# A change to a kernel

A Trainium2 kernel in raw Bass. Each change is traced through the code before it is run; then its result is given, and at the end why.

## The inputs

From the reference program:

~~~python
kernel_name = 'mk_cond_seq_d2_seqx_r2_ed7e4c'
~~~

The reference program's inputs, by name, type and shape:

~~~text
x: float32 [128, 128, 1024]
itok_B_1_2: int32 [128]
L0_cond_W_down: float32 [3, 1024, 512]
L0_cond_b_down: float32 [3, 512]
L0_cond_W_up: float32 [3, 512, 1024]
L0_cond_b_up: float32 [3, 1024]
L0_cond_gamma: float32 [3, 1024]
L0_cond_beta: float32 [3, 1024]
L1_cond_W_down: float32 [3, 1024, 512]
L1_cond_b_down: float32 [3, 512]
L1_cond_W_up: float32 [3, 512, 1024]
L1_cond_b_up: float32 [3, 1024]
L1_cond_ln_w: float32 [3, 1024]
L1_cond_ln_b: float32 [3, 1024]
~~~

## The kernel

This version passes the check below. Parts that the changes do not touch are left out, as marked.

~~~python
import concourse.bass as bass
import numpy as np
from concourse import mybir
from contextlib import ExitStack
NB = 128
H = 1024
K = 512
NP = NB // 2 + 1
NSLOT = 2 * NP
NPH = 2 * NP
XB = 6
M = 6
EPS = 1e-5
class Pair:
    def __init__(self, c, j=None):
        self.c, self.j = c, j
    def __add__(self, d):
        return Pair(self.c + d, self.j)
    def exists(self):
        return self.j is not None or 0 <= self.c < NPH
    def first(self):
        return self.j is None and self.c == 0
    def last(self):
        return self.j is None and self.c == NPH - 1
    def layer(self):
        return int(self.c >= NP)
    def times(self, per, plus=0):
        n = per * self.c + plus
        return n if self.j is None else self.j * (per * M) + n
    def slot(self, e):
        return 2 * (self.c % (XB // 2)) + e
    def lap(self, n):
        k = self.c // n + 1
        return k if self.j is None else self.j * (M // n) + k
def routed_adapters(nc, x, xB, itok, Wd, bd, Wu, bu, ga, be, out):
    fp32 = mybir.dt.float32
    fp32r = mybir.dt.float32r
    i32 = mybir.dt.int32
    ALU = mybir.AluOpType
    ACT = mybir.ActivationFunctionType
    ctx = ExitStack()
    with ctx:
        def sb(name, shape, dt=fp32):
            return ctx.enter_context(nc.sbuf_tensor(name, shape, dt))
        def pb(name, shape):
            return ctx.enter_context(nc.psum_tensor(name, shape, fp32))
        def sem(name):
            return ctx.enter_context(nc.semaphore(name))
# ... lines 49 to 55 left out
        cbd = sb("cbd", [128, K])
        cbu = sb("cbu", [128, H])
# ... lines 58 to 80 left out
        c_first = sb("c_first", [1, 1], i32)
        c_q = sb("c_q", [1, NPH + 2], i32)
        c_new = sb("c_new", [1, NPH + 1], i32)
        c_near = sb("c_near", [1, NPH + 2], i32)
        c_far = sb("c_far", [1, NPH + 2], i32)
        rf, tf, kf, rq = (xt[:, 0, (NB + 1) * n:(NB + 1) * (n + 1)] for n in range(4))
        less, z0, z1 = (xt[:, 1, NB * n:NB * (n + 1)] for n in range(3))
        m0, m1, oneh = (xt[:, 2, NSLOT * n:NSLOT * (n + 1)] for n in range(3))
        pD = [pb("pD0", [128, K]), pb("pD1", [128, K])]
        bX = [pb("bX0", [128, K]), pb("bX1", [128, K])]
        bZ = pb("bZ", [128, K])
# ... lines 92 to 96 left out
        io = xt[:, 5, 0:NSLOT + 1].bitcast(i32)
        htok = nc.dram_tensor("htok", [2, 128, K], fp32).ap()
        mid = nc.dram_tensor("mid", [NSLOT, 128, H], fp32).ap()
        s_it, s_io, s_id, s_p, s_first, s_oh, s_pc, s_ctl, s_far = (sem(n) for n in (
            "s_it", "s_io", "s_id", "s_p", "s_first", "s_oh", "s_pc", "s_ctl", "s_far"))
        s_rd0 = [sem(f"s_rd0{k}") for k in range(4)]
        s_rd = sem("s_rd")
        s_ru = sem("s_ru")
        f_rd = sem("f_rd")
        f_ru = sem("f_ru")
        s_bd = sem("s_bd")
        s_bu = sem("s_bu")
        s_gb = sem("s_gb")
        s_bz = sem("s_bz")
        s_cb = sem("s_cb")
        s_cg = sem("s_cg")
        s_seen = sem("s_seen")
        s_alone = sem("s_alone")
        s_zero = sem("s_zero")
        s_bits = sem("s_bits")
        s_wdh = sem("s_wdh")
        s_wdl = sem("s_wdl")
        s_wd = [sem(f"s_wd{k}") for k in range(2)]
        s_wuh = sem("s_wuh")
        s_wul = sem("s_wul")
        s_wu = [sem(f"s_wu{k}") for k in range(2)]
        s_sub = sem("s_sub")
        s_xq = [sem(f"s_xq{k}") for k in range(2)]
        s_x = [sem(f"s_x{k}") for k in range(XB)]
# ... lines 126 to 129 left out
        s_sd = sem("s_sd")
# ... lines 131 to 152 left out
        def count(eng, s, p, per, plus):
            if p.exists():
                eng.wait_ge(s, p.times(per, plus))
        def steps(eng, body, low, high, ahead, behind):
            for first in (behind, NP + 5):
                for c in range(low, first):
                    body(Pair(c))
                turns = (first // NP * NP + NP - ahead - first) // M
                with eng.Fori(0, turns) as j:
                    for m in range(M):
                        body(Pair(first + m, j))
                low = first + M * turns
            for c in range(low, high):
                body(Pair(c))
        def halves(begin, end):
            def body(i):
                end(i + -1)
                begin(i)
            return body
        def plain_steps(eng, body, low, high):
            for c in range(low, M):
                body(Pair(c))
# ... lines 175 to 180 left out
        def blocks_landed(eng, p, e):
            if p.layer() == 0:
                eng.wait_ge(s_xq[e], p.times(16, 16))
            else:
                eng.wait_ge(s_xq[e], p.times(64, 64 - 48 * NP))
        def turned(eng, p, e):
            eng.wait_ge(s_T, p.times(2, e + 1 - 2 * NP))
        def when(eng, flags, p, do):
            if p.exists() and not p.first():
                with eng.If(eng.value_load(flags[0:1, bass.ds(p.times(1), 1)], min_val=0, max_val=1) == 1):
                    do(p)
        def when_new(eng, p, do):
            if p.first():
                do(p)
            else:
                when(eng, c_new, p, do)
        class Phases:
            def __init__(self, eng, name, begun=0):
                self.eng = eng
                self.reg = eng.alloc_register(name)
                eng.reg_mov(self.reg, begun)
            def next(self):
                before = self.eng.snap(self.reg)
                self.eng.reg_add(self.reg, self.reg, 1)
                return before
        def fetch_down(eng, row, c):
            eng.wait_ge(f_rd, c + 1)
            eng.dma_start(rwd[:, :, :].rearrange("p k n -> p (k n)"), Wd[row, :, :].rearrange("a p n -> (a p) n"))\
               .then_inc(s_rd, 16)
        def fetch_up(eng, row, c):
            eng.wait_ge(f_ru, c + 1)
            eng.dma_start(rwu[:, :, :, :, :].rearrange("p g c n k -> p (g c n k)"),
                          Wu[row, :, :].rearrange("a p n -> (a p) n")).then_inc(s_ru, 16)
# ... lines 214 to 217 left out
        def _(eng):
# ... lines 219 to 221 left out
            def adapter(p):
                return bass.ds(eng.value_load(c_q[0:1, bass.ds(p.times(1), 1)], min_val=0, max_val=5), 1)
# ... lines 224 to 230 left out
            def up_biases(p):
                row = adapter(p)
                count(eng, s_sz, p + -1, 1, 1)
                eng.dma_start(cbu[:, :], bu[row, :].broadcast_to([128, H])).then_inc(s_bu, 16)
# ... lines 235 to 239 left out
            def load_blocks(p, e):
                if not p.exists():
                    return
                if p.layer() == 0:
                    o = item(p, e)
                    count(eng, s_xl, p + -1, 2, e + 1)
                    eng.dma_start(xq[:, e, :, :].rearrange("p b n -> p (b n)"),
                                  xB[bass.ds(o, 1), :, :].rearrange("a p n -> (a p) n")).then_inc(s_xq[e], 16)
                else:
                    o = p.times(2, e - 2 * NP)
                    if (p + -1).layer() == 0:
                        count(eng, s_xl, p + -1, 2, e + 1)
                    else:
                        turned(eng, p + -1, e)
                    for a in range(4):
                        eng.dma_start(xq[32 * a:32 * a + 32, e, :, :],
                                      mid[bass.ds(o, 1), :, 256 * a:256 * a + 256]
                                      .rearrange("a (b j) n -> (a j) b n", j=32)).then_inc(s_xq[e], 16)
            def load_rows(p, e):
                if p.exists():
                    k = p.slot(e)
                    o = item(p, e) if p.layer() == 0 else p.times(2, e - 2 * NP)
                    if (p + -3).exists():
                        eng.wait_ge(s_st[k], (p + -3).lap(3) * 16)
                    eng.dma_start(xt[:, k, :], (x if p.layer() == 0 else mid)[bass.ds(o, 1), :, :]
                                  .rearrange("a p n -> (a p) n")).then_inc(s_x[k], 16)
# ... lines 266 to 277 left out
            def store(p, e):
                if p.last():
                    store_last(p, e)
                elif p.exists():
                    k = p.slot(e)
                    o = p.times(2, e) if p.layer() == 0 else item(p, e)
                    if p.layer() == 1 and e == 1:
                        eng.wait_ge(s_st[p.slot(0)], p.lap(3) * 16)
                        eng.sem_inc(s_alone, 1)
                    count(eng, s_o, p, 2, e + 1)
                    eng.dma_start((mid if p.layer() == 0 else out)[bass.ds(o, 1), :, :].rearrange("a p n -> (a p) n"),
                                  xt[:, k, :]).then_inc(s_st[k], 16)
            def store_h(p, e):
                if p.exists():
                    if (p + -1).exists():
                        eng.wait_ge(s_hq[e], (p + -1).times(64, 64))
                        eng.sem_inc(s_alone, 1)
                    count(eng, s_hg, p, 2, e + 1)
                    eng.dma_start(htok[e, :, :], hg[:, e, :]).then_inc(s_hs[e], 16)
            def load_h(p, e):
                if p.exists():
                    count(eng, s_H, p + -1, 2, e + 1)
                    eng.sem_inc(s_alone, 1)
                    eng.wait_ge(s_hs[e], p.times(16, 16))
                    for a in range(4):
                        eng.dma_start(hq[32 * a:32 * a + 32, e, :, :],
                                      htok[e, :, 128 * a:128 * a + 128].rearrange("(b j) n -> j b n", j=32))\
                           .then_inc(s_hq[e], 16)
            eng.wait_ge(s_first, 1)
            row = bass.ds(eng.value_load(c_first[0:1, 0:1], min_val=0, max_val=2), 1)
            eng.dma_start(cbd[:, :], bd[row, :].broadcast_to([128, K])).then_inc(s_bd, 16)
            eng.wait_ge(f_rd, 1)
            for q in range(4):
                eng.dma_start(rwd[:, 2 * q:2 * q + 2, :].rearrange("p k n -> p (k n)"),
                              Wd[row, :, 2 * K * q:2 * K * q + 2 * K].rearrange("a p n -> (a p) n")).then_inc(s_rd0[q], 16)
            eng.wait_ge(s_ctl, 1)
            def step(i):
                u, v, w, z = i + -3, i + -1, i + -2, i + -4
                load_h(v, 0)
                store_h(v, 1)
                load_blocks(i + 1, 1)
                load_h(v, 1)
                if not (i + 1).first():
                    when_new(eng, i + 1, down_bias)
                load_rows(w, 0)
                load_rows(w, 1)
                store(z, 0)
                store_h(i, 0)
                load_blocks(i + 2, 0)
                store(z, 1)
                when_new(eng, u, gains)
                if i.first():
                    up_biases(i)
                if not v.first():
                    when_new(eng, v, up_biases)
            steps(eng, step, -1, NPH + 4, 2, 6)
            for k in range(4):
                p = Pair(NPH - 3 + k // 2)
                eng.wait_ge(s_st[p.slot(k % 2)], p.lap(3) * 16)
# ... lines 337 to 339 left out
        def _(eng):
            eng.iota(io[:, 0:NSLOT], pattern=[[1, NSLOT]], base=0, channel_multiplier=0).then_inc(s_io, 1)
            eng.iota(io[:, NSLOT:NSLOT + 1], pattern=[[1, 1]], base=0, channel_multiplier=1).then_inc(s_io, 1)
            eng.memset(mhalf[:, :], -0.5).then_inc(s_id, 1)
            eng.memset(rooth[:, :], float(H) ** 0.5).then_inc(s_id, 1)
            eng.memset(zero[:, :], 0.0).then_inc(s_zero, 1)
            eng.wait_ge(s_id, 2)
            eng.wait_ge(s_ctl, 1)
            pg = Phases(eng, "pl_gb")
            def take_gb(p):
                eng.wait_ge(s_gb, pg.next() * 32 + 32)
                eng.sem_inc(s_seen, 1)
            def norm(p):
# ... lines 353 to 360 left out
            def norm_last(p, e):
                n = 2 * (p.c % 2) + e
                count(eng, s_var, p, 1, e + 1)
                eng.tensor_tensor(rstd[:, n:n + 1], var[:, n:n + 1], mhalf[:, 0:1], ALU.pow).then_inc(s_rs, 1)
                count(eng, s_rs, p, 2, 2 * e + 1)
                eng.tensor_tensor(rstd[:, n:n + 1], rstd[:, n:n + 1], rooth[:, 0:1], ALU.mult).then_inc(s_rs, 1)
            def shift(p, e):
                if p.exists():
                    k = p.slot(e)
                    count(eng, s_z, p, 2, e + 1)
                    eng.tensor_tensor(xt[:, k, :], xt[:, k, :], cgb[:, 1, :], ALU.add).then_inc(s_o, 1)
            def sums(p):
                if p.exists():
                    a1, a2 = hT[:, 0, 0:256], hT[:, 0, 256:512]
                    b1, b2 = hT[:, 1, 0:256], hT[:, 1, 256:512]
                    count(eng, s_hl, p + -1, 4, 3)
                    count(eng, s_H, p, 2, 2)
                    eng.tensor_tensor(cs[:, 0, :], b1, b2, ALU.add).then_inc(s_S, 1)
                    count(eng, s_S, p, 4, 1)
                    eng.tensor_tensor(cs[:, 1, :], cs[:, 0, :], a1, ALU.subtract).then_inc(s_S, 1)
                    eng.tensor_tensor(cs[:, 2, :], a1, b1, ALU.subtract).then_inc(s_S, 1)
                    count(eng, s_S, p, 4, 2)
                    eng.tensor_tensor(cs[:, 3, :], a2, cs[:, 1, :], ALU.subtract).then_inc(s_S, 1)
            def step(i):
                w, z = i + -2, i + -4
                sums(w)
                if z.exists():
                    when_new(eng, z, take_gb)
                    eng.sem_inc(s_cg, 1)
                if z.last():
                    norm_last(z, 0)
                    norm_last(z, 1)
                else:
                    norm(z)
                    shift(z, 0)
                    shift(z, 1)
            plain_steps(eng, step, 0, NPH + 4)
        @block.tensor
        def _(eng):
            eng.wait_ge(s_zero, 1)
            for bank in pD:
                last = eng.matmul(bank[:, :], zero[:, 0:128], zero[:, 0:K], start=True, stop=True)
            last.then_inc(s_bits, 1)
            eng.wait_ge(s_oh, 2)
            eng.matmul(pC[0:1, 0:NSLOT], jf[:, :], oneh[:, :], start=True, stop=True)
            eng.matmul(pC[0:1, NSLOT:2 * NSLOT], rf[:, NB:NB + 1], oneh[:, :], start=False, stop=True,
                       skip_group_check=True).then_inc(s_pc, 1)
            for bank in bX + [bZ]:
                last = eng.matmul(bank[:, :], zero[:, 0:128], zero[:, 0:K], start=True, stop=True)
            last.then_inc(s_bits, 1)
            def down(i, e, q):
                if i.exists():
# ... lines 413 to 421 left out
                    if e == 1:
                        last.then_inc(s_Db, 1)
                    elif q == 3:
                        last.then_inc(s_Da, 1)
            def product(u, n, left, bank, start=False):
                if u.exists():
                    count(eng, s_wu[n // 4], u, 1, 1)
                    for c in range(2):
                        for m, (a, w) in enumerate(((hh, wuh), (hh, wul), (hl, wuh))):
                            last = eng.matmul(bank[:, :], a[:, left, 128 * c:128 * c + 128], w[:, n, c, :],
                                              start=(start and c == 0 and m == 0), stop=(c == 1 and m == 2),
                                              skip_group_check=True)
                    last.then_inc(s_P, 1)
            def step(i):
                u = i + -3
                X = bX[u.c % 2]
                count(eng, s_hl, u, 4, 1)
                count(eng, s_sx, u, 1, 1)
                product(u, 0, 0, X)
                down(i, 0, 0)
                count(eng, s_hl, u, 4, 2)
                count(eng, s_sz, u, 1, 1)
                product(u, 1, 1, bZ)
                down(i, 0, 1)
                count(eng, s_v, u, 7, 1)
                product(u, 2, 2, X)
                down(i, 0, 2)
                count(eng, s_hl, u, 4, 3)
                count(eng, s_v, u, 7, 2)
                product(u, 3, 4, bZ)
                down(i, 0, 3)
                count(eng, s_v, u, 7, 3)
                product(u, 4, 3, X)
                down(i, 1, 0)
                count(eng, s_hl, u, 4, 4)
                count(eng, s_v, u, 7, 4)
                product(u, 5, 5, bZ, True)
                down(i, 1, 1)
                count(eng, s_v, u, 7, 5)
                product(u, 6, 6, X)
                down(i, 1, 2)
                down(i, 1, 3)
            plain_steps(eng, step, 0, NPH + 3)
        @block.scalar
        def _(eng):
            eng.wait_ge(s_id, 2)
            eng.activation(gelu_set[:, :], mhalf[:, :], ACT.Gelu)
            eng.wait_ge(s_ctl, 1)
            eng.wait_ge(s_far, 1)
            fd = Phases(eng, "ac_fd", 1)
            fu = Phases(eng, "ac_fu", 1)
            pd = [Phases(eng, f"ac_pd{g}") for g in range(2)]
            pg = [Phases(eng, f"ac_pu{g}") for g in range(2)]
            def adapter(p):
                return bass.ds(eng.value_load(c_q[0:1, bass.ds(p.times(1), 1)], min_val=0, max_val=5), 1)
            def load_down(p):
                fetch_down(eng, adapter(p), fd.next())
            def load_up(p):
                fetch_up(eng, adapter(p), fu.next())
            def high_wd(p, c, q):
                count(eng, s_Db, p + -1, 4, q + 1)
                if p.first():
                    eng.wait_ge(s_rd0[q], 16)
                else:
                    eng.wait_ge(s_rd, c * 16)
                eng.activation(wdh[:, 2 * q:2 * q + 2, :], rwd[:, 2 * q:2 * q + 2, :], ACT.Copy).then_inc(s_wdh, 1)
            def take_wd_0(p):
                c = pd[0].next()
                high_wd(p, c, 0)
                high_wd(p, c, 1)
                eng.wait_ge(s_bd, c * 16 + 16)
                eng.sem_inc(s_seen, 1)
            def take_wd_1(p):
                c = pd[1].next()
                high_wd(p, c, 2)
                high_wd(p, c, 3)
            def high_wu(n, block):
                eng.activation(wuh[:, n, :, :], block, ACT.Copy).then_inc(s_wuh, 1)
            def take_wu_0(p):
                c = pg[0].next()
                count(eng, s_P, p + -1, 7, 4)
                eng.wait_ge(s_ru, c * 16 + 16)
                high_wu(0, b11)
                eng.wait_ge(s_sub, c * 4 + 1)
                high_wu(1, b12)
                eng.wait_ge(s_sub, c * 4 + 2)
                high_wu(2, t2)
                high_wu(3, b22)
            def take_wu_2(p):
                c = pg[1].next()
                eng.wait_ge(s_sub, c * 4 + 4)
                count(eng, s_P, p + -1, 7, 7)
                high_wu(4, b11)
                high_wu(5, b21)
                high_wu(6, t4)
            def high_x(p, e):
                if p.exists():
                    if p.layer() == 0:
                        blocks_landed(eng, p, e)
                        src = xq[:, e, :, :].rearrange("p b n -> p (b n)")
                    else:
                        turned(eng, p, e)
                        src = xT[:, :]
                    if e == 0:
                        count(eng, s_Da, p + -1, 1, 1)
                    else:
                        count(eng, s_Db, p + -1, 4, 4)
                    eng.activation(xh[:, e, :], src, ACT.Copy).then_inc(s_xh, 1)
            def gelu(p, e):
                if p.exists():
                    if e == 0:
                        count(eng, s_Da, p, 1, 1)
                    else:
                        count(eng, s_Db, p, 4, 4)
                    if (p + -1).exists():
                        eng.wait_ge(s_hs[e], (p + -1).times(16, 16))
                    eng.activation(hg[:, e, :], pD[e][:, :], ACT.Gelu).then_inc(s_hg, 1)
            def seed_d(p, e):
                if p.exists():
                    if p.first():
                        eng.wait_ge(s_bits, 1)
                    count(eng, s_hg, p + -1, 2, e + 1)
                    eng.activation(pD[e][:, :], cbd[:, :], ACT.Copy).then_inc(s_sd, 1)
            def seed_x(p):
                if p.exists():
                    if p.first():
                        eng.wait_ge(s_bits, 2)
                    count(eng, s_cb, p, 1, 1)
                    count(eng, s_v, p + -2, 7, 7)
                    eng.activation(bX[p.c % 2][:, :], cbu[:, 0:K], ACT.Copy).then_inc(s_sx, 1)
            def seed_z(p):
                if p.exists():
                    if p.first():
                        eng.wait_ge(s_bits, 2)
                    count(eng, s_cb, p, 1, 1)
                    count(eng, s_v, p + -1, 7, 6)
                    eng.activation(bZ[:, :], cbu[:, K:H], ACT.Copy).then_inc(s_sz, 1)
            def high_h(w, g):
                u = w + -1
                if w.exists():
                    count(eng, s_P, u, 7, 2 * g + 1)
                    if g == 0:
                        count(eng, s_H, w, 2, 1)
                        dst, src = hh[:, 0, :], hT[:, 0, 0:256]
                    elif g == 3:
                        count(eng, s_H, w, 2, 2)
                        dst, src = hh[:, 5:7, :], hT[:, :, 256:512]
                    else:
                        count(eng, s_S, w, 4, 2 * g)
                        dst, src = hh[:, 2 * g - 1:2 * g + 1, :], cs[:, 2 * g - 2:2 * g, :]
                    eng.activation(dst, src, ACT.Copy).then_inc(s_hh, 1)
            def square(u, e, m):
                if u.exists():
                    b = u.c % 2
                    n = 2 * b + e
                    k = 2 * e + m
                    if m == 0:
                        count(eng, s_nm, u, 2, e + 1)
                    count(eng, s_sq, u, 4, k)
                    eng.activation(junk[:, :], xt[:, u.slot(e), K * m:K * m + K], ACT.Square, bias=nmean[:, n:n + 1],
                                   accum_out=ssq[:, b, m, e:e + 1]).then_inc(s_sq, 1)
            def normal(p, e):
                if p.exists() and not p.last():
                    n, k = 2 * (p.c % 2) + e, p.slot(e)
                    count(eng, s_rs, p, 2, 2)
                    count(eng, s_n, p, 2, e + 1)
                    eng.activation(xt[:, k, :], xt[:, k, :], ACT.Copy, scale=rstd[:, n:n + 1]).then_inc(s_z, 1)
            def begin(i):
                when_new(eng, i, take_wd_1)
                high_x(i, 1)
                gelu(i + -1, 1)
                seed_d(i, 1)
                high_h(i + -2, 0)
                if i.first():
                    fetch_up(eng, adapter(i), 0)
                when_new(eng, i + -3, take_wu_2)
                if i.j is None and i.c == 2:
                    take_wu_0(Pair(0))
                when(eng, c_near, i + -2, load_up)
                when(eng, c_far, i, load_up)
                when(eng, c_near, i + 1, load_down)
                when(eng, c_far, i + 2, load_down)
            def end(i):
                u, w = i + -3, i + -2
                high_h(w, 1)
                normal(u + -1, 0)
                high_x(i + 1, 0)
                gelu(i, 0)
                high_h(w, 2)
                when(eng, c_new, w, take_wu_0)
                when_new(eng, i + 1, take_wd_0)
                seed_d(i + 1, 0)
                normal(u + -1, 1)
                seed_x(w)
                seed_z(w)
                square(u, 0, 0)
                square(u, 0, 1)
                high_h(w, 3)
                square(u, 1, 0)
                square(u, 1, 1)
            steps(eng, halves(begin, end), -1, NPH + 5, 0, 5)
        @block.vector
        def _(eng):
            chain = [0]
            def link(ins):
                chain[0] += 1
                ins.then_inc(s_p, 1)
                eng.wait_ge(s_p, chain[0])
            n0, n1, par0, par1, own, pos, edge = (ct[:, n:n + 1] for n in range(7))
            eng.sem_inc(f_rd, 1)
            eng.sem_inc(f_ru, 1)
            eng.wait_ge(s_it, 32)
            eng.wait_ge(s_io, 2)
            eng.tensor_copy(jf[:, :], io[:, NSLOT:NSLOT + 1]).then_inc(s_oh, 1)
            link(eng.tensor_scalar(tf[:, :], it[:, :], 0.0, 3.0, ALU.is_lt, ALU.mult))
            link(eng.tensor_tensor(tf[:, :], tf[:, :], it[:, :], ALU.add))
            link(eng.tensor_scalar(rf[:, :], tf[:, :], 0.0, 2.0, ALU.max, ALU.min))
            eng.tensor_copy(c_first[:, :], rf[0:1, 0:1]).then_inc(s_first, 1)
            link(eng.tensor_scalar(rq[:, :], rf[:, :], rf[:, 0:1], None, ALU.subtract))
            link(eng.tensor_scalar(tf[:, :], rq[:, :], 0.0, 3.0, ALU.is_lt, ALU.mult))
# ... lines 642 to 657 left out
            link(eng.tensor_copy(ct[:, 2:4], ci[:, :]))
            eng.tensor_scalar(m0[:, :], io[:, 0:NSLOT], n0, par0, ALU.is_ge, ALU.mult).then_inc(s_p, 1)
            chain[0] += 1
            link(eng.tensor_scalar(edge, n1, n0, par0, ALU.add, ALU.add))
            eng.tensor_tensor(m0[:, :], io[:, 0:NSLOT], m0[:, :], ALU.subtract).then_inc(s_p, 1)
            chain[0] += 1
            link(eng.tensor_scalar(m1[:, :], io[:, 0:NSLOT], edge, par1, ALU.is_ge, ALU.mult))
            link(eng.tensor_tensor(m0[:, :], m0[:, :], m1[:, :], ALU.subtract))
            eng.tensor_scalar(oneh[:, :], m0[:, :], float(NB - 1), pos, ALU.min, ALU.is_equal).then_inc(s_oh, 1)
            eng.wait_ge(s_pc, 1)
            heads = pC[0:1, NSLOT:2 * NSLOT].rearrange("p (n two) -> p n two", two=2)[:, :, 0]
            eng.tensor_copy(c_ord[:, :], pC[0:1, 0:NSLOT])
# ... lines 670 to 672 left out
            link(eng.tensor_scalar(c_q[:, NP:NPH], heads, 3.0, None, ALU.add))
            eng.tensor_tensor(c_new[:, 1:NPH], c_q[:, 1:NPH], c_q[:, 0:NPH - 1], ALU.not_equal).then_inc(s_ctl, 1)
            eng.wait_ge(s_ctl, 1)
            eng.memset(c_near[:, 0:1], 0)
            eng.memset(c_near[:, NPH:NPH + 2], 0)
            eng.memset(c_far[:, NPH:NPH + 2], 0)
            eng.tensor_tensor(c_near[:, 1:2], c_new[:, 1:2], c_new[:, 0:1], ALU.min)
            link(eng.tensor_tensor(c_near[:, 2:NPH], c_new[:, 1:NPH - 1], c_new[:, 0:NPH - 2], ALU.max))
            link(eng.tensor_tensor(c_near[:, 2:NPH], c_near[:, 2:NPH], c_new[:, 2:NPH], ALU.min))
            eng.tensor_tensor(c_far[:, 0:NPH], c_new[:, 0:NPH], c_near[:, 0:NPH], ALU.subtract).then_inc(s_far, 1)
            eng.wait_ge(s_far, 1)
            pd = [Phases(eng, f"ve_pd{g}") for g in range(2)]
            pt = Phases(eng, "ve_pt")
            pg = [Phases(eng, f"ve_pu{g}") for g in range(2)]
            def low_wd(c, q):
                eng.wait_ge(s_wdh, c * 4 + (q + 1))
                s = slice(2 * q, 2 * q + 2)
                eng.tensor_tensor(wdl[:, s, :], rwd[:, s, :], wdh[:, s, :].bitcast(fp32), ALU.subtract)\
                   .then_inc(s_wdl, 1)
            def take_wd_0(p):
                c = pd[0].next()
                low_wd(c, 0)
                low_wd(c, 1)
                eng.wait_ge(s_wdl, c * 4 + 2)
                eng.sem_inc(s_seen, 1)
            def take_wd_1(p):
                c = pd[1].next()
                low_wd(c, 2)
                low_wd(c, 3)
                eng.wait_ge(s_wdl, c * 4 + 4)
                eng.sem_inc(f_rd, 1)
            def low_wu(c, n, block):
                eng.wait_ge(s_wuh, c + (n + 1))
                eng.tensor_tensor(wul[:, n, :, :], block, wuh[:, n, :, :].bitcast(fp32), ALU.subtract)\
                   .then_inc(s_wul, 1)
            def factors(p):
                c = pt.next()
                eng.wait_ge(s_ru, c * 16 + 16)
                eng.tensor_tensor(b12, b12, b11, ALU.subtract).then_inc(s_sub, 1)
                eng.wait_ge(s_sub, c * 4 + 1)
                eng.tensor_tensor(t2, b22, b12, ALU.subtract).then_inc(s_sub, 1)
                eng.wait_ge(s_sub, c * 4 + 2)
                eng.tensor_tensor(t4, b21, t2, ALU.subtract).then_inc(s_sub, 1)
            def take_wu_0(p):
                c = pg[0].next()
                eng.wait_ge(s_bu, c * 16 + 16)
                eng.tensor_tensor(cbu[:, K:H], cbu[:, K:H], cbu[:, 0:K], ALU.subtract).then_inc(s_bz, 1)
                low_wu(c * 7, 0, b11)
                low_wu(c * 7, 1, b12)
                low_wu(c * 7, 2, t2)
                low_wu(c * 7, 3, b22)
                eng.wait_ge(s_wul, c * 7 + 1)
                eng.tensor_tensor(b11, t2, b11, ALU.subtract).then_inc(s_sub, 1)
                eng.wait_ge(s_wul, c * 7 + 4)
                eng.sem_inc(s_seen, 1)
                eng.wait_ge(s_bz, c + 1)
                eng.sem_inc(s_seen, 1)
            def take_wu_2(p):
                c = pg[1].next()
                low_wu(c * 7, 4, b11)
                low_wu(c * 7, 5, b21)
                low_wu(c * 7, 6, t4)
                eng.wait_ge(s_wul, c * 7 + 7)
                eng.sem_inc(f_ru, 1)
            def ready(p, s):
                if p.exists():
                    eng.sem_inc(s, 1)
            def transpose_x(p, e):
                if p.exists() and p.layer() == 1:
                    blocks_landed(eng, p, e)
                    if e == 0:
                        count(eng, s_xl, p + -1, 2, 2)
                    else:
                        count(eng, s_xl, p, 2, 1)
                    eng.transpose(xT[:, :].rearrange("p (k b j) -> p k b j", b=4, j=32),
                                  xq[:, e, :, :].rearrange("p b (k i) -> p k b i", i=32)).then_inc(s_T, 1)
            def low_x(p, e):
                if p.exists():
                    src = xT[:, :] if p.layer() == 1 else xq[:, e, :, :].rearrange("p b n -> p (b n)")
                    count(eng, s_xh, p, 2, e + 1)
                    eng.tensor_tensor(xl[:, e, :], src, xh[:, e, :].bitcast(fp32), ALU.subtract).then_inc(s_xl, 1)
            def transpose_h(p, e):
                if p.exists():
                    eng.wait_ge(s_hq[e], p.times(64, 64))
                    count(eng, s_S, p + -1, 4, 4)
                    count(eng, s_hl, p + -1, 4, 4)
                    eng.transpose(hT[:, e, :].rearrange("p (k b j) -> p k b j", b=4, j=32),
                                  hq[:, e, :, :].rearrange("p b (k i) -> p k b i", i=32)).then_inc(s_H, 1)
            def low_h(w, g):
                if w.exists():
                    if g == 0:
                        blocks, src = hl[:, 0, :], hT[:, 0, 0:256]
                        high = hh[:, 0, :]
                    elif g == 3:
                        blocks, src, high = hl[:, 5:7, :], hT[:, :, 256:512], hh[:, 5:7, :]
                    else:
                        n = 2 * g - 1
                        blocks, high = hl[:, n:n + 2, :], hh[:, n:n + 2, :]
                        src = cs[:, n - 1:n + 1, :]
                    count(eng, s_hh, w, 4, g + 1)
                    eng.tensor_tensor(blocks, src, high.bitcast(fp32), ALU.subtract).then_inc(s_hl, 1)
            def half(u, e, n):
                return xt[:, u.slot(e), K * n:K * n + K]
            def onto(u, n, bank, e, m):
                if u.exists():
                    if n < 3:
                        eng.wait_ge(s_x[u.slot(e)], u.lap(3) * 16)
                    count(eng, s_P, u, 7, n)
                    eng.tensor_tensor(half(u, e, m), bank[:, :], half(u, e, m), ALU.add).then_inc(s_v, 1)
            def last_onto(u, n, bank, e, m, after):
                if u.exists():
                    b = u.c % 2
                    if after is not None:
                        count(eng, s_v, u, 7, after)
                    count(eng, s_P, u, 7, n)
                    eng.scalar_tensor_tensor(out=half(u, e, m), in0=bank[:, :], scalar=1.0, in1=half(u, e, m),
                                             op0=ALU.mult, op1=ALU.add,
                                             accum_out=ys[:, b, 2 * e + m:2 * e + m + 1]).then_inc(s_v, 1)
            def mean(u, e, n):
                if u.exists():
                    b = u.c % 2
                    count(eng, s_v, u, 7, n)
                    eng.tensor_scalar(nmean[:, 2 * b + e:2 * b + e + 1], ys[:, b, 2 * e:2 * e + 1],
                                      ys[:, b, 2 * e + 1:2 * e + 2], -1.0 / H, ALU.add, ALU.mult).then_inc(s_nm, 1)
            def variance(u):
                if u.exists():
                    b = u.c % 2
                    count(eng, s_sq, u, 4, 4)
                    eng.scalar_tensor_tensor(out=var[:, 2 * b:2 * b + 2], in0=ssq[:, b, 0, :], scalar=H * EPS,
                                             in1=ssq[:, b, 1, :], op0=ALU.add, op1=ALU.add).then_inc(s_var, 1)
            def scale(u, e):
                if u.exists():
                    n, k = 2 * (u.c % 2) + e, u.slot(e)
                    count(eng, s_sq, u, 4, 2 * e + 2)
                    count(eng, s_cg, u, 1, 1)
                    eng.scalar_tensor_tensor(out=xt[:, k, :], in0=xt[:, k, :], scalar=nmean[:, n:n + 1],
                                             in1=cgb[:, 0, :], op0=ALU.add, op1=ALU.mult).then_inc(s_n, 1)
# ... lines 810 to 814 left out
            def finish(u, e):
                n, k = 2 * (u.c % 2) + e, u.slot(e)
                count(eng, s_n, u, 2, e + 1)
                count(eng, s_rs, u, 2, 2 * e + 2)
                for m in range(2):
                    h = slice(K * m, K * m + K)
                    eng.scalar_tensor_tensor(out=xt[:, k, h], in0=xt[:, k, h], scalar=rstd[:, n:n + 1],
                                             in1=cgb[:, 1, h], op0=ALU.mult, op1=ALU.add).then_inc(s_f, 1)
            def last_rows(u):
                variance_last(u, 0)
                scale(u, 0)
                variance_last(u, 1)
                finish(u, 0)
                scale(u, 1)
                finish(u, 1)
            def begin(i):
                u, w = i + -3, i + -2
                transpose_h(w, 0)
                transpose_h(w, 1)
                when_new(eng, i, take_wd_1)
                ready(i, s_wd[1])
                onto(u, 1, bX[u.c % 2], 0, 0)
                low_x(i, 1)
                onto(u, 2, bZ, 1, 1)
                low_h(w, 0)
                if i.j is None and i.c == 2:
                    take_wu_0(Pair(0))
            def end(i):
                u, w = i + -3, i + -2
                X = bX[u.c % 2]
                if (u + -1).last():
                    last_rows(u + -1)
                    return
                if u.last():
                    variance(u + -1)
                onto(u, 3, X, 0, 1)
                when_new(eng, u, take_wu_2)
                ready(u, s_wu[1])
                when(eng, c_near, w, factors)
                if not u.last():
                    variance(u + -1)
                scale(u + -1, 0)
                scale(u + -1, 1)
                low_h(w, 1)
                last_onto(u, 4, bZ, 0, 1, 3)
                transpose_x(i + 1, 0)
                last_onto(u, 5, X, 1, 1, 2)
                low_x(i + 1, 0)
                last_onto(u, 6, bZ, 0, 0, 1)
                mean(u, 0, 6)
                when(eng, c_new, w, take_wu_0)
                ready(w, s_cb)
                ready(w, s_wu[0])
                transpose_x(i + 1, 1)
                when(eng, c_far, i + -1, factors)
                when_new(eng, i + 1, take_wd_0)
                ready(i + 1, s_wd[0])
                low_h(w, 2)
                last_onto(u, 7, X, 1, 0, None)
                mean(u, 1, 7)
                low_h(w, 3)
                if i.j is None and i.c == 1:
                    factors(Pair(0))
            steps(eng, halves(begin, end), -1, NPH + 5, 0, 5)
_OUT = ((NB, 128, H), "float32")
def kernel(x, itok_B_1_2, L0_cond_W_down, L0_cond_b_down, L0_cond_W_up, L0_cond_b_up, L0_cond_gamma, L0_cond_beta,
           L1_cond_W_down, L1_cond_b_down, L1_cond_W_up, L1_cond_b_up, L1_cond_ln_w, L1_cond_ln_b):
# ... lines 882 to 898 left out
    for name, a in given.items():
        a = np.ascontiguousarray(a)
        arrays[f"in_{name}"] = a
        args.append(nc.dram_tensor(f"in_{name}", a.shape, mybir.dt.from_np(a.dtype), kind="ExternalInput").ap())
    out = nc.dram_tensor("out_0", _OUT[0], mybir.dt.from_np(np.dtype(_OUT[1])), kind="ExternalOutput").ap()
# ... lines 904 to 907 left out
~~~

## The check

Each version is built for the chip and then run in the instruction-level simulator with its race detector on. The run must end, and the outputs must be finite and agree with the reference within bounds. A version can fail by a data race, a semaphore race, a deadlock, NaN or inf, wrong values, a read of memory that it has not written, or a refusal by the build. The simulator fills memory that was never written with NaN and refuses most reads of bytes that still belong to an earlier tile.

## Change 1, to the kernel above

~~~diff
--- before.py
+++ after.py
@@ -81,8 +81,8 @@
         c_first = sb("c_first", [1, 1], i32)
         c_q = sb("c_q", [1, NPH + 2], i32)
         c_new = sb("c_new", [1, NPH + 1], i32)
-        c_near = sb("c_near", [1, NPH + 2], i32)
-        c_far = sb("c_far", [1, NPH + 2], i32)
+        c_near = sb("c_near", [1, NPH], i32)
+        c_kind = sb("c_kind", [1, NPH + 2], i32)
         rf, tf, kf, rq = (xt[:, 0, (NB + 1) * n:(NB + 1) * (n + 1)] for n in range(4))
         less, z0, z1 = (xt[:, 1, NB * n:NB * (n + 1)] for n in range(3))
         m0, m1, oneh = (xt[:, 2, NSLOT * n:NSLOT * (n + 1)] for n in range(3))
@@ -97,8 +97,8 @@
         io = xt[:, 5, 0:NSLOT + 1].bitcast(i32)
         htok = nc.dram_tensor("htok", [2, 128, K], fp32).ap()
         mid = nc.dram_tensor("mid", [NSLOT, 128, H], fp32).ap()
-        s_it, s_io, s_id, s_p, s_first, s_oh, s_pc, s_ctl, s_far = (sem(n) for n in (
-            "s_it", "s_io", "s_id", "s_p", "s_first", "s_oh", "s_pc", "s_ctl", "s_far"))
+        s_it, s_io, s_id, s_p, s_first, s_oh, s_pc, s_ctl, s_kind = (sem(n) for n in (
+            "s_it", "s_io", "s_id", "s_p", "s_first", "s_oh", "s_pc", "s_ctl", "s_kind"))
         s_rd0 = [sem(f"s_rd0{k}") for k in range(4)]
         s_rd = sem("s_rd")
         s_ru = sem("s_ru")
@@ -119,7 +119,7 @@
         s_wd = [sem(f"s_wd{k}") for k in range(2)]
         s_wuh = sem("s_wuh")
         s_wul = sem("s_wul")
-        s_wu = [sem(f"s_wu{k}") for k in range(2)]
+        s_wu = [sem(f"s_wu{k}") for k in range(3)]
         s_sub = sem("s_sub")
         s_xq = [sem(f"s_xq{k}") for k in range(2)]
         s_x = [sem(f"s_x{k}") for k in range(XB)]
@@ -185,15 +185,27 @@
                 eng.wait_ge(s_xq[e], p.times(64, 64 - 48 * NP))
         def turned(eng, p, e):
             eng.wait_ge(s_T, p.times(2, e + 1 - 2 * NP))
-        def when(eng, flags, p, do):
-            if p.exists() and not p.first():
-                with eng.If(eng.value_load(flags[0:1, bass.ds(p.times(1), 1)], min_val=0, max_val=1) == 1):
+        class Kinds:
+            def __init__(self, eng, name):
+                self.eng = eng
+                self.regs = [eng.alloc_register(f"{name}{k}") for k in range(M)]
+            def read(self, p):
+                if p.exists():
+                    self.eng.reg_load(self.regs[p.c % M], c_kind[0:1, bass.ds(p.times(1), 1)])
+            def when_far(self, p, do):
+                if p.exists() and not p.first():
+                    with self.eng.If(self.eng.snap(self.regs[p.c % M]) == 1):
+                        do(p)
+            def when_near(self, p, do):
+                if p.exists() and not p.first():
+                    with self.eng.If(self.eng.snap(self.regs[p.c % M]) == 2):
+                        do(p)
+            def when_new(self, p, do):
+                if p.first():
                     do(p)
-        def when_new(eng, p, do):
-            if p.first():
-                do(p)
-            else:
-                when(eng, c_new, p, do)
+                elif p.exists():
+                    with self.eng.If(self.eng.snap(self.regs[p.c % M]) >= 1):
+                        do(p)
         class Phases:
             def __init__(self, eng, name, begun=0):
                 self.eng = eng
@@ -311,25 +323,28 @@
                 eng.dma_start(rwd[:, 2 * q:2 * q + 2, :].rearrange("p k n -> p (k n)"),
                               Wd[row, :, 2 * K * q:2 * K * q + 2 * K].rearrange("a p n -> (a p) n")).then_inc(s_rd0[q], 16)
             eng.wait_ge(s_ctl, 1)
+            eng.wait_ge(s_kind, 1)
+            kinds = Kinds(eng, "sp_kind")
             def step(i):
                 u, v, w, z = i + -3, i + -1, i + -2, i + -4
+                kinds.read(i + 1)
                 load_h(v, 0)
                 store_h(v, 1)
                 load_blocks(i + 1, 1)
                 load_h(v, 1)
                 if not (i + 1).first():
-                    when_new(eng, i + 1, down_bias)
+                    kinds.when_new(i + 1, down_bias)
                 load_rows(w, 0)
                 load_rows(w, 1)
                 store(z, 0)
                 store_h(i, 0)
                 load_blocks(i + 2, 0)
                 store(z, 1)
-                when_new(eng, u, gains)
+                kinds.when_new(u, gains)
                 if i.first():
                     up_biases(i)
                 if not v.first():
-                    when_new(eng, v, up_biases)
+                    kinds.when_new(v, up_biases)
             steps(eng, step, -1, NPH + 4, 2, 6)
             for k in range(4):
                 p = Pair(NPH - 3 + k // 2)
@@ -345,7 +360,9 @@
             eng.memset(zero[:, :], 0.0).then_inc(s_zero, 1)
             eng.wait_ge(s_id, 2)
             eng.wait_ge(s_ctl, 1)
+            eng.wait_ge(s_kind, 1)
             pg = Phases(eng, "pl_gb")
+            kinds = Kinds(eng, "pl_kind")
             def take_gb(p):
                 eng.wait_ge(s_gb, pg.next() * 32 + 32)
                 eng.sem_inc(s_seen, 1)
@@ -385,7 +402,8 @@
                 w, z = i + -2, i + -4
                 sums(w)
                 if z.exists():
-                    when_new(eng, z, take_gb)
+                    kinds.read(z)
+                    kinds.when_new(z, take_gb)
                     eng.sem_inc(s_cg, 1)
                 if z.last():
                     norm_last(z, 0)
@@ -425,7 +443,7 @@
                         last.then_inc(s_Da, 1)
             def product(u, n, left, bank, start=False):
                 if u.exists():
-                    count(eng, s_wu[n // 4], u, 1, 1)
+                    count(eng, s_wu[min(n // 2, 2)], u, 1, 1)
                     for c in range(2):
                         for m, (a, w) in enumerate(((hh, wuh), (hh, wul), (hl, wuh))):
                             last = eng.matmul(bank[:, :], a[:, left, 128 * c:128 * c + 128], w[:, n, c, :],
@@ -467,7 +485,8 @@
             eng.wait_ge(s_id, 2)
             eng.activation(gelu_set[:, :], mhalf[:, :], ACT.Gelu)
             eng.wait_ge(s_ctl, 1)
-            eng.wait_ge(s_far, 1)
+            eng.wait_ge(s_kind, 1)
+            kinds = Kinds(eng, "ac_kind")
             fd = Phases(eng, "ac_fd", 1)
             fu = Phases(eng, "ac_fu", 1)
             pd = [Phases(eng, f"ac_pd{g}") for g in range(2)]
@@ -489,8 +508,6 @@
                 c = pd[0].next()
                 high_wd(p, c, 0)
                 high_wd(p, c, 1)
-                eng.wait_ge(s_bd, c * 16 + 16)
-                eng.sem_inc(s_seen, 1)
             def take_wd_1(p):
                 c = pd[1].next()
                 high_wd(p, c, 2)
@@ -587,33 +604,35 @@
                     count(eng, s_n, p, 2, e + 1)
                     eng.activation(xt[:, k, :], xt[:, k, :], ACT.Copy, scale=rstd[:, n:n + 1]).then_inc(s_z, 1)
             def begin(i):
-                when_new(eng, i, take_wd_1)
+                kinds.read(i + 2)
+                kinds.when_new(i, take_wd_1)
                 high_x(i, 1)
                 gelu(i + -1, 1)
                 seed_d(i, 1)
                 high_h(i + -2, 0)
                 if i.first():
                     fetch_up(eng, adapter(i), 0)
-                when_new(eng, i + -3, take_wu_2)
+                kinds.when_new(i + -3, take_wu_2)
                 if i.j is None and i.c == 2:
                     take_wu_0(Pair(0))
-                when(eng, c_near, i + -2, load_up)
-                when(eng, c_far, i, load_up)
-                when(eng, c_near, i + 1, load_down)
-                when(eng, c_far, i + 2, load_down)
             def end(i):
                 u, w = i + -3, i + -2
+                kinds.when_near(w, load_up)
+                kinds.when_far(i, load_up)
+                kinds.when_near(i + 1, load_down)
+                kinds.when_far(i + 2, load_down)
                 high_h(w, 1)
                 normal(u + -1, 0)
                 high_x(i + 1, 0)
                 gelu(i, 0)
                 high_h(w, 2)
-                when(eng, c_new, w, take_wu_0)
-                when_new(eng, i + 1, take_wd_0)
+                if not w.first():
+                    kinds.when_new(w, take_wu_0)
                 seed_d(i + 1, 0)
                 normal(u + -1, 1)
                 seed_x(w)
                 seed_z(w)
+                kinds.when_new(i + 1, take_wd_0)
                 square(u, 0, 0)
                 square(u, 0, 1)
                 high_h(w, 3)
@@ -674,16 +693,17 @@
             eng.tensor_tensor(c_new[:, 1:NPH], c_q[:, 1:NPH], c_q[:, 0:NPH - 1], ALU.not_equal).then_inc(s_ctl, 1)
             eng.wait_ge(s_ctl, 1)
             eng.memset(c_near[:, 0:1], 0)
-            eng.memset(c_near[:, NPH:NPH + 2], 0)
-            eng.memset(c_far[:, NPH:NPH + 2], 0)
+            eng.memset(c_kind[:, NPH:NPH + 2], 0)
             eng.tensor_tensor(c_near[:, 1:2], c_new[:, 1:2], c_new[:, 0:1], ALU.min)
             link(eng.tensor_tensor(c_near[:, 2:NPH], c_new[:, 1:NPH - 1], c_new[:, 0:NPH - 2], ALU.max))
             link(eng.tensor_tensor(c_near[:, 2:NPH], c_near[:, 2:NPH], c_new[:, 2:NPH], ALU.min))
-            eng.tensor_tensor(c_far[:, 0:NPH], c_new[:, 0:NPH], c_near[:, 0:NPH], ALU.subtract).then_inc(s_far, 1)
-            eng.wait_ge(s_far, 1)
+            eng.tensor_tensor(c_kind[:, 0:NPH], c_new[:, 0:NPH], c_near[:, 0:NPH], ALU.add).then_inc(s_kind, 1)
+            eng.wait_ge(s_kind, 1)
+            kinds = Kinds(eng, "ve_kind")
             pd = [Phases(eng, f"ve_pd{g}") for g in range(2)]
             pt = Phases(eng, "ve_pt")
-            pg = [Phases(eng, f"ve_pu{g}") for g in range(2)]
+            pb = Phases(eng, "ve_pb")
+            pg = [Phases(eng, f"ve_pu{g}") for g in range(3)]
             def low_wd(c, q):
                 eng.wait_ge(s_wdh, c * 4 + (q + 1))
                 s = slice(2 * q, 2 * q + 2)
@@ -713,22 +733,28 @@
                 eng.tensor_tensor(t2, b22, b12, ALU.subtract).then_inc(s_sub, 1)
                 eng.wait_ge(s_sub, c * 4 + 2)
                 eng.tensor_tensor(t4, b21, t2, ALU.subtract).then_inc(s_sub, 1)
+            def bias(p):
+                c = pb.next()
+                eng.wait_ge(s_bu, c * 16 + 16)
+                eng.tensor_tensor(cbu[:, K:H], cbu[:, K:H], cbu[:, 0:K], ALU.subtract).then_inc(s_bz, 1)
+                eng.wait_ge(s_bz, c + 1)
+                eng.sem_inc(s_seen, 1)
             def take_wu_0(p):
                 c = pg[0].next()
-                eng.wait_ge(s_bu, c * 16 + 16)
-                eng.tensor_tensor(cbu[:, K:H], cbu[:, K:H], cbu[:, 0:K], ALU.subtract).then_inc(s_bz, 1)
                 low_wu(c * 7, 0, b11)
                 low_wu(c * 7, 1, b12)
+                eng.wait_ge(s_wul, c * 7 + 2)
+                eng.sem_inc(s_seen, 1)
+            def take_wu_1(p):
+                c = pg[1].next()
                 low_wu(c * 7, 2, t2)
                 low_wu(c * 7, 3, b22)
                 eng.wait_ge(s_wul, c * 7 + 1)
                 eng.tensor_tensor(b11, t2, b11, ALU.subtract).then_inc(s_sub, 1)
                 eng.wait_ge(s_wul, c * 7 + 4)
                 eng.sem_inc(s_seen, 1)
-                eng.wait_ge(s_bz, c + 1)
-                eng.sem_inc(s_seen, 1)
             def take_wu_2(p):
-                c = pg[1].next()
+                c = pg[2].next()
                 low_wu(c * 7, 4, b11)
                 low_wu(c * 7, 5, b21)
                 low_wu(c * 7, 6, t4)
@@ -829,49 +855,53 @@
                 finish(u, 1)
             def begin(i):
                 u, w = i + -3, i + -2
-                transpose_h(w, 0)
-                transpose_h(w, 1)
-                when_new(eng, i, take_wd_1)
-                ready(i, s_wd[1])
-                onto(u, 1, bX[u.c % 2], 0, 0)
-                low_x(i, 1)
-                onto(u, 2, bZ, 1, 1)
-                low_h(w, 0)
-                if i.j is None and i.c == 2:
-                    take_wu_0(Pair(0))
-            def end(i):
-                u, w = i + -3, i + -2
                 X = bX[u.c % 2]
                 if (u + -1).last():
                     last_rows(u + -1)
                     return
+                kinds.read(i + 1)
+                transpose_h(w, 0)
+                transpose_h(w, 1)
+                onto(u, 1, X, 0, 0)
+                kinds.when_new(i, take_wd_1)
+                ready(i, s_wd[1])
+                low_x(i, 1)
+                onto(u, 2, bZ, 1, 1)
+                low_h(w, 0)
                 if u.last():
                     variance(u + -1)
                 onto(u, 3, X, 0, 1)
-                when_new(eng, u, take_wu_2)
-                ready(u, s_wu[1])
-                when(eng, c_near, w, factors)
+                kinds.when_new(u, take_wu_2)
+                ready(u, s_wu[2])
+                kinds.when_near(w, factors)
                 if not u.last():
                     variance(u + -1)
                 scale(u + -1, 0)
                 scale(u + -1, 1)
-                low_h(w, 1)
                 last_onto(u, 4, bZ, 0, 1, 3)
                 transpose_x(i + 1, 0)
                 last_onto(u, 5, X, 1, 1, 2)
+                kinds.when_new(w, bias)
+                ready(w, s_cb)
                 low_x(i + 1, 0)
                 last_onto(u, 6, bZ, 0, 0, 1)
                 mean(u, 0, 6)
-                when(eng, c_new, w, take_wu_0)
-                ready(w, s_cb)
+            def end(i):
+                u, w = i + -3, i + -2
+                if (u + -1).last():
+                    return
+                low_h(w, 1)
+                transpose_x(i + 1, 1)
+                kinds.when_new(w, take_wu_0)
                 ready(w, s_wu[0])
-                transpose_x(i + 1, 1)
-                when(eng, c_far, i + -1, factors)
-                when_new(eng, i + 1, take_wd_0)
+                low_h(w, 2)
+                last_onto(u, 7, bX[u.c % 2], 1, 0, None)
+                mean(u, 1, 7)
+                kinds.when_far(i + -1, factors)
+                kinds.when_new(w, take_wu_1)
+                ready(w, s_wu[1])
+                kinds.when_new(i + 1, take_wd_0)
                 ready(i + 1, s_wd[0])
-                low_h(w, 2)
-                last_onto(u, 7, X, 1, 0, None)
-                mean(u, 1, 7)
                 low_h(w, 3)
                 if i.j is None and i.c == 1:
                     factors(Pair(0))
~~~

### Trace

1. The hunks, in order.
 - `c_near` shrinks to NPH entries. `c_far` becomes `c_kind` with NPH+2 entries, and `s_far` becomes `s_kind`.
 - `s_wu` grows to three semaphores.
 - `when`/`when_new` become the class `Kinds`, with six registers per engine.
 - SP waits on `s_kind` and reads a kind for `i+1`.
 - Pool waits on `s_kind` and reads the kind of `z`.
 - PE `product` waits on `s_wu[min(n // 2, 2)]`.
 - ACT waits on `s_kind`. `take_wd_0` loses `eng.wait_ge(s_bd, c * 16 + 16)` and a `s_seen` increment.
 - ACT `begin`/`end`: the weight fetches move to `end`, and `take_wd_0` moves after `seed_d`, `seed_x` and `seed_z`.
 - VE builds `c_kind` with an add. `bias` and `take_wu_1` are split off.
 - VE `begin`/`end` are reordered over `xt`, `xT`, `xl`, `hl`, `wul` and `cbu`.

2. Table values. `c_kind = c_new + c_near`, and `c_near` is a min that includes `c_new` of the same index. An unchanged adapter gives 0, new and far gives 1, new and near gives 2. `>= 1`, `== 1` and `== 2` therefore match the old three flags. `c_near[:, 2:NPH]`, `[1:2]` and `[0:1]` fill all NPH entries, and the two tail entries of `c_kind` are memset. Every reader engine has `eng.wait_ge(s_kind, 1)`. The writer of `c_new[0]` is in left-out lines 670 to 672, and the old code read that entry too.

3. Do the six registers hold what is needed? ACT reads `i+2` in `begin(i)` and uses `i-3` up to `i+2`, which is six live values. The read overwrites `i-4`. With body(0), `end(-1)` runs, then `begin(0)`. `end(-1)` asks `when_far` for pair 1, whose register was loaded by `kinds.read(i + 2)` in `begin(-1)`. Pair 0 is always handled by `p.first()`. SP and VE read `i+1` and use back to `i-3`, which is five live values. Pool reads `z` directly before use. In the loops the index is `j*6 + c` and the register is `c % 6`, so the two stay aligned.

4. Product waits. n 0 and 1 take `s_wu[0]`, 2 and 3 take `s_wu[1]`, 4 to 6 take `s_wu[2]`. VE gives `ready(w, s_wu[0])` after `take_wu_0`, which waits for `s_wul >= c*7 + 2`. It gives `ready(w, s_wu[1])` after `take_wu_1`, which waits for `c*7 + 4`. It gives `ready(u, s_wu[2])` after `take_wu_2`, which waits for 7. The high halves are covered, since each `low_wu` waits `s_wuh` first. This closes.

5. Can the reordering deadlock? Trip i=3, w=1, u=0.
 - VE `begin(3)` may run `factors(1)` if near. It needs `s_ru` from ACT `load_up` at the start of `end(3)`.
 - That load waits on `f_ru`, given by VE `take_wu_2(0)` earlier in the same `begin(3)`. Its `s_wuh` values come from ACT `begin(3)`. There is no cycle.
 - VE `low_x(4,0)` needs ACT `high_x(4,0)` in `end(3)`. That waits on `s_Da` for pair 3, from PE `down(3,0,3)`.
 - PE reaches it after products 0 to 3, which need `s_v` 1 and 2 of pair 0. VE has given both by then.
 - ACT `normal(u-1)` and `high_h(w,1)` need `s_n`, `s_rs`, `s_P` 3 and `s_S`, none of them behind the stalled VE point.
 - ACT `seed_z(1)` needs `s_v` 6 of pair 0 and `s_cb` of pair 1, both in VE `begin(3)`. `last_onto` 6 needs PE product 5, whose `s_v` 4 precedes it.
 - ACT then runs `take_wd_0(4)`, while VE waits for `s_wdh` only at the end of `end(3)`. This closes.

6. First load of the up weights. VE `factors(Pair(0))` ends `end(1)`. ACT `take_wu_0(Pair(0))` is in `begin(2)`. VE takes blocks 0 to 3 in `end(2)` through `when_new(w, ...)` with w=0. `bias(Pair(0))` runs in `begin(2)` and waits `s_bu >= 16`. `s_sub` runs 1, 2, 3 in `factors` and 4 in `take_wu_1`, and ACT's `take_wu_2` waits for 4. In `take_wu_1`, b11 is overwritten after `s_wul >= c*7 + 1`, which follows the high copy of block 0. The counts agree.

7. Is `cbu` safe? `bias` waits for its DMA through `s_bu`, subtracts, waits `s_bz`, and only then `ready(w, s_cb)` is given. `seed_x` and `seed_z` wait on `s_cb`. The next load waits on `s_sz`. The bias path has its own wait for the DMA.

8. Now `cbd`, the down bias. SP writes it: `eng.dma_start(cbd[:, :], bd[row, :]...).then_inc(s_bd, 16)`. ACT reads it: `eng.activation(pD[e][:, :], cbd[:, :], ACT.Copy).then_inc(s_sd, 1)` in `seed_d`. Before the change, `take_wd_0(Pair(0))` ran just ahead of `seed_d(i + 1, 0)` in `end(-1)` and held `eng.wait_ge(s_bd, c * 16 + 16)`. That line is gone. Does another wait carry the order?

9. Walk ACT up to the first `seed_d`. The waits are `s_id >= 2`, `s_ctl >= 1`, `s_kind >= 1`, then in `end(-1)` those of `high_x(0,0)`: `s_xq[0] >= 16`. `seed_d` itself waits `s_bits >= 1`, and `s_hg` is skipped for pair -1. `s_id` is Pool memsets, `s_ctl` and `s_kind` are VE table work, `s_bits` is PE zero matmuls. `take_wd_0`, with its `s_rd0` waits, now comes after. None of these is raised by the completion of the `cbd` DMA.

10. Could `s_xq[0]` stand in, if its DMA was issued later than the `cbd` load? The Trainium skill's DMA page ("Two DMAs through the same engine are not ordered") says only the completion semaphore says that data has landed, and that sharing a queue or engine is not a substitute. It was not: SP issues the first `xq` load ahead of the `cbd` load, so its `s_xq` count says nothing of `cbd` and the order is not carried.

11. Later pairs. `down_bias` is left out, so what it waits on is not known. As an SP routine it issues the reload of `cbd`, and `seed_d(i + 1, 0)` for a new adapter again has no `s_bd` wait on ACT. VE's `take_wd_0` waits only `s_wdh` and `s_wdl`. No printed line anywhere now waits on `s_bd`. Pair 0 is decided without `down_bias`, because `if not (i + 1).first()` skips it.

12. Timing in the first trip. The `cbd` transfer is issued after `s_first`, well before the table work ends, so its bytes have probably landed when ACT reads them and the numbers may look right. The write and the read of `cbd` still have nothing between them, on every schedule.

13. Remaining places. VE's local `pb = Phases(...)` shadows the PSUM helper only inside that function, where the helper is not used. `transpose_x(i+1,1)` still waits `s_xl` for the first half before overwriting `xT`. Both close.

14. The table, the product counts and the reordering hold. The fault is the removed `s_bd` wait: the DMA write of `cbd` and ACT's read in `seed_d` are unordered from pair 0 on. The forecast is a data race reported by the detector.

Verdict before the run: it fails with a data race (chance of passing: 5 in 100).

### Result

The version failed with a data race.

~~~text
RaceCondition: Single-core race (core 0)
READ(cbd) without proper synchronization with prior op WRITE(cbd) that updates s_bd to 16, but this READ only waited on s_bd >= 0. The prior op is SDMA packets on HWDGE queue of SP (qSPDynamicHW) engines 0,1,2,3,4,5,6,7,8,9,10,11,12,13,14,15 (#3 on engine 0).
Prior Instruction I-69 :  SP DMACopy out=[dt.float32@cbd_set:[[512, 128], [1, 512]], R64[SP_bcreg0_lo:SP_bcreg0_hi]] in=[dt.float32@in_bd_set:R[SP_tmp_67][[0, 128], [1, 512]], R64[SP_bcreg0_lo:SP_bcreg0_hi]] queue=qSPDynamicHW mode=Copy oob_is_err=True cce_op=AluOpType.bypass single_packet=False ant_dge_precooked=True  update:S[s_bd]+=16
Current Instruction I-8405 : ACT Activation wait:S[s_bits]>=1 out=[dt.float32@pD0_set:[[512, 128], [1, 512]]] in=[dt.float32@cbd_set:[[512, 128], [1, 512]], 0, 1, 0] func=ActivationFunctionType.Copy  update:S[s_sd]++1
~~~

## Trying a fix

Steps 8 and 9 found it: I-69 is SP's load of `cbd`, raising `s_bd` to 16; I-8405 is ACT's first `seed_d`, carrying only `s_bits >= 1`. The repair needs an `s_bd` wait before `seed_d(i + 1, 0)`, for reloads too, leaving `take_wd_0` in its new place.

~~~diff
--- before.py
+++ after.py
@@ -490,4 +490,5 @@
             fd = Phases(eng, "ac_fd", 1)
             fu = Phases(eng, "ac_fu", 1)
+            ps = Phases(eng, "ac_ps")
             pd = [Phases(eng, f"ac_pd{g}") for g in range(2)]
             pg = [Phases(eng, f"ac_pu{g}") for g in range(2)]
@@ -505,4 +506,7 @@
                     eng.wait_ge(s_rd, c * 16)
                 eng.activation(wdh[:, 2 * q:2 * q + 2, :], rwd[:, 2 * q:2 * q + 2, :], ACT.Copy).then_inc(s_wdh, 1)
+            def take_bd(p):
+                eng.wait_ge(s_bd, ps.next() * 16 + 16)
+                eng.sem_inc(s_seen, 1)
             def take_wd_0(p):
                 c = pd[0].next()
@@ -629,4 +633,5 @@
                 if not w.first():
                     kinds.when_new(w, take_wu_0)
+                kinds.when_new(i + 1, take_bd)
                 seed_d(i + 1, 0)
                 normal(u + -1, 1)
~~~

ACT now waits for 16 more counts of `s_bd` per new adapter before the first seed, and `seed_d(i + 1, 1)` follows on the same engine. SP issues the reload in step i without needing that seed, so no cycle is seen. One more register and one more `If` are the new costs. The left-out `down_bias`, and a fault hidden behind this early race, remain the risks. Chance of passing: 84 in 100.

The patched version deadlocked.

~~~text
DeadlockException: Deadlock detected!
simulate(): machine quiescent with 7 timeline(s) still parked — deadlock:
  Core 0: DVE waits for ACT, ACT waits for DVE.
  The program has branches, so an instruction said to be still to come may never run.
  Core 0: DVE is stuck at I-16901 (TensorTensor, kernel.py:784): s_xh (Sem152) is 130 and must be >= 131. ACT I-11135 (Activation, kernel.py:550) would add 1, but comes 1 instruction after I-11134, where ACT is stuck; 21 more instructions would add to it.
  Core 0: ACT is stuck at I-11134 (EventSemaphore, just before kernel.py:550): s_T (Sem151) is 0 and must be >= 1. DVE I-16915 (StreamTranspose, kernel.py:778) would add 1, but comes 8 instructions after I-16901, where DVE is stuck; 21 more instructions would add to it.
[cut]
~~~

### A second try, on top of the first

The `cbd` race is gone; it hid another fault. DVE waits in `low_x` for `s_xh >= 131`, pair 65, half 0. ACT waits in `high_x` for `s_T >= 1`, that same half's transpose. `transpose_x` stands before `low_x` in VE's `begin`, but `layer()` is decided when the body is traced. With `ahead` 0 the first `Fori` has (65 - 5) // 6 = 10 turns and covers bodies 5 to 64. In body 64, `i + 1` is pair 65 but is traced with `c` = 11: layer 0, no transpose. Change 1 moved these calls from `end` to `begin`, one pair further ahead. The second loop likewise reaches body 129, whose `i + 1` is the missing pair 130. VE's `ahead` must be 1. ACT asks `layer()` only for the body's own pair, so its 0 stays.

~~~diff
--- before.py
+++ after.py
@@ -911,5 +911,5 @@
                 if i.j is None and i.c == 1:
                     factors(Pair(0))
-            steps(eng, halves(begin, end), -1, NPH + 5, 0, 5)
+            steps(eng, halves(begin, end), -1, NPH + 5, 1, 5)
 _OUT = ((NB, 128, H), "float32")
 def kernel(x, itok_B_1_2, L0_cond_W_down, L0_cond_b_down, L0_cond_W_up, L0_cond_b_up, L0_cond_gamma, L0_cond_beta,
~~~

Each VE loop now has 59 // 6 = 9 turns, ending before bodies 59 and 124, so `i + 1` stays in its layer and exists. Body 64 is traced plainly and emits the transpose, whose blocks SP loads in step 63. Indices and registers keep their stride of six. The risk is a further fault in layer 1 or the tail, neither yet run, or in the larger unrolled program. Chance of passing: 86 in 100.

The patched version passed the check.

The run confirms both patches together; it was not made on a chip, and no run tested the loop hunk alone. The patch cures both faults. It keeps the moved `take_wd_0` and gives up only looped VE bodies, now traced one by one, plus one register and one call of `kinds.when_new` on ACT, which is an `If` in each body traced for a later pair. "VE's `ahead` must be 1" is too strict: 2 also gives 9 turns in each loop, 58 // 6. No further place to mend shows in the printed lines.

## Why change 1 failed

The rule that decides the race comes from the Trainium skill's DMA page: the ordering that a kernel author has is the completion semaphore, whose full increment says that the data has landed. Before the change, ACT's `take_wd_0` held that wait and stood ahead of `seed_d(i + 1, 0)`; the change deleted the wait and moved the helper behind the read.

The second rule comes from the kernel's code. A `Fori` body is traced once, with the values of `c` of its first turn, so `layer()` is fixed for all its turns, and `exists()` is always true in it. A loop must therefore end early enough that the furthest pair on which a body asks `layer()` is still in that layer and exists. Before the change VE asked it for no pair beyond the body's own, since `end(i)` runs in body `i + 1`, and `ahead` 0 was enough.

A chip has no order for `cbd` either, since none of the waits ahead of the first `seed_d` shows that its load has completed. Stale bias is possible there, though for pair 0 the early issue makes a hit uncommon (likely, not run).

The trace in hindsight. The verdict is right, but step 14 is false where it says that the reordering holds, and the "This closes" of step 5 rests on trip i=3 alone. Step 3 checked the registers against the loop index but did not ask what `layer()` gives for `i + 1` in the last looped body; the first try's run showed that as a deadlock. The race message named no second fault, since the race was reported first.

Steps 8 and 9 decided the race: the `s_bd` wait is gone, and the waits ahead of the first `seed_d` were listed without finding a substitute. The first message confirms both. Step 10 closed the tempting stand-in `s_xq[0]`, whose load SP issues ahead of the `cbd` load. Step 12, "have probably landed", is a guess about time that the runs do not test. Step 2 leaves the writer of `c_new[0]`, and step 11 leaves `down_bias`, to left-out lines; the verdict needs neither.

The patched version keeps the six registers, the three-way `s_wu` and the split `take_wu_1`, which supports steps 3, 4 and 6 on those points. It also keeps VE's new order inside `begin` and `end`: only the reach of VE's loops had to change for it.

To carry over. When a helper that mixes several waits is thinned or moved behind another call, list each semaphore it waited for and find the next readers of the buffers that those waits guarded. A read of a DMA-filled operand must be ordered after that DMA's completion; a wait for the full count of its own semaphore does this, made by the reading engine or by another engine whose later signal the reader waits for. When a call moves to an earlier trip of a loop that is traced once, recheck at the loop's last trip each choice that is made while tracing.
